# A change to a kernel

A Trainium2 kernel in raw Bass. Each change is traced through the code before it is run; then its result is given, and at the end why.

## The inputs

From the reference program:

~~~python
kernel_name = 'mk_conv_preact_d1_conv_nhwc384_r2_3da043'
_drawn_inputs = setup_inputs
def setup_inputs(seed: int=0):
    np.random.seed(seed)
    _w = jnp.asarray
    def _rec_inputs():
        import jax
        import jax.numpy as jnp
        _gk = jax.random.key(seed)
        x = 0.0001064 + 1 * jax.random.normal(jax.random.fold_in(_gk, 1), (2, 128, 128, 192), jnp.float32)
        return x
    x = _rec_inputs()
    def _L0_conv_setup():
        import jax, jax.numpy as jnp
        import numpy as np
        WINDOW = (1, 5, 20)
        FILL = 1.0
        def box_sum(x, axis, w):
            if w == 1:
                return x
            lo = w // 2
            hi = w - lo - 1
            xm = jnp.moveaxis(x, axis, -1)
            shp = xm.shape
            xr = xm.reshape(-1, 1, shp[-1])
            k = jnp.ones((1, 1, w), x.dtype)
            y = jax.lax.conv_general_dilated(xr, k, window_strides=(1,), padding=[(lo, hi)])
            return jnp.moveaxis(y.reshape(shp), -1, axis)
        key = jax.random.key(seed)
        x = jax.random.normal(key, (2, 128, 128, 192), dtype=jnp.float32)
        return {'x': x}
    _L0_conv_all = _L0_conv_setup()
    _L0_conv_in = {k: v for k, v in _L0_conv_all.items() if k in ()}
    del _L0_conv_all
    return {'x': x}
def setup_inputs(seed=0):
    import zlib
    import numpy as np
    out = dict(_drawn_inputs(seed))
    spreads = {}
    factors = {}
    for name, (base, spread) in spreads.items():
        noise = np.random.default_rng([zlib.crc32(name.encode()), seed]).standard_normal(out[name].shape)
        drawn = base * np.exp(spread * noise) if base else spread * noise
        out[name] = jnp.asarray(drawn.astype(out[name].dtype))
    for name, factor in factors.items():
        out[name] = (out[name] * factor).astype(out[name].dtype)
    return out
~~~

## The kernel

This version passes the check below.

~~~python
from contextlib import ExitStack
import concourse.bass as bass
from concourse import mybir
F32 = mybir.dt.float32
ALU = mybir.AluOpType
ACT = mybir.ActivationFunctionType
AX = mybir.AxisListType
BATCH, ROWS, W, C = 2, 128, 128, 192
GROUPS = 32
GC = C // GROUPS
W_WIN, C_WIN = 5, 20
W_LO = W_WIN // 2
C_LO = C_WIN // 2
C_HI = C_WIN - C_LO - 1
EPS = 1e-5
TINY = 1e-26
PAIR = 2
PCOLS = PAIR * C
CHUNKS = PCOLS // 128
DUO = 2
DROWS = DUO * PAIR
DCOLS = DUO * PCOLS
STEP_DUOS = 2
STEP = STEP_DUOS * DROWS
STEPS = ROWS // STEP
DUOS = ROWS // DROWS
TOTAL = BATCH * DUOS
LAST = TOTAL - 1
SPAN = [(max(128 * j - C_HI, 0), min(128 * (j + 1) + C_LO, PCOLS)) for j in range(CHUNKS)]
SPAN_AT = [sum(b - a for a, b in SPAN[:j]) for j in range(CHUNKS + 1)]
SPANS = SPAN_AT[CHUNKS]
RAW = 14
RAW_DUOS = RAW * STEP_DUOS
FIRST_FILL = RAW_DUOS - 2
SLOTS = RAW + STEPS
HALF = STEPS // 2
XC2_SLOT, S2_SLOT, LATE_SLOTS = HALF, HALF + 2, 2
SUM_SLOT = HALF + 4
FIRST_SUMMED, SUMMED_OF = DUOS + 3, (2, 3)
SUM_RING = 2
PITCH = C + C_LO
REACH = PITCH + C
BLOCKS = (REACH + C_WIN - 1) // C_WIN
LINE = BLOCKS * C_WIN
PADDED = PAIR * PITCH + C_WIN
LOADS = 8
LOAD_STEPS = STEPS // LOADS
LOAD_DUOS = LOAD_STEPS * STEP_DUOS
BOX_AHEAD = 2
SQUARE_AHEAD = 3
CENTRE_AHEAD = 4
SWAPPED = RAW_DUOS - BOX_AHEAD
XC_RING, U_RING, Q_RING, RATIO_RING = 3, 2, 2, 3
LATE_RING = LATE_SLOTS * STEP_DUOS
EARLY_BLOCK = ROWS // LOADS
BLOCK = 32
SPB = BLOCK // STEP
LATE_SETS = ((0, 2), (1, 3))
TRIPLES = (2 * LOADS, 2 * len(LATE_SETS))
COUNT = tuple(ROWS * GC // n for n in TRIPLES)
SET_FROM = (11, 20)
PER_DUO, PER_LATE_DUO = 3, 6
JOIN_AT, MEAN_AT, VAR_AT = 29, 29, 30
EDGES = [(w, W_LO + 1 + min(w, W - 1 - w)) for w in (0, 1, W - 2, W - 1)]
COEFS = 1 + len(EDGES)
def window_ratio_kernel(nc, x, out):
    ctx = ExitStack()
    with ctx:
        sb = lambda name, shape: ctx.enter_context(nc.sbuf_tensor(name, shape, F32))
        ps = lambda name: ctx.enter_context(nc.psum_tensor(name, [128, DUO, 512], F32))
        sem = lambda name: ctx.enter_context(nc.semaphore(name))
        xs = sb("xs", [128, SLOTS * STEP, C])
        xc = sb("xc", [128, XC_RING, DCOLS])
        u = sb("u", [128, U_RING, DCOLS])
        q = sb("q", [128, Q_RING, DCOLS])
        ratio = sb("ratio", [128, RATIO_RING, DCOLS])
        b5 = sb("b5", [128, W])
        b5d = sb("b5d", [128, W])
        b20 = sb("b20", [128, SPANS])
        b20_r = [sb("b20_r", [128, SPANS]), b20]
        mean_c = [sb(f"mean_c{b}", [128, PAIR, C]) for b in range(BATCH)]
        averager = [sb(f"averager{b}", [128, 128]) for b in range(BATCH)]
        c1_row = u[:, 0, 0:W]
        coefs = q[0:1, 1, 0:W]
        offsets = sb("offsets", [128, CHUNKS, COEFS])
        triples = [ratio[:, 0:2, :].rearrange("p a b -> p (a b)").rearrange("p (g t k) -> p g t k", g=GROUPS, k=3),
                   sb("late_triples", [128, GROUPS, TRIPLES[1], 3])]
        late_dev = sb("late_dev", [128, GROUPS, TRIPLES[1]])
        mean_sum = sb("mean_sum", [128, GROUPS])
        dev_sum = sb("dev_sum", [128, GROUPS])
        ssq_c = sb("ssq_c", [128, PAIR, C])
        inv_var = sb("inv_var", [128, CHUNKS])
        S, U, D, N = ps("S"), ps("U"), ps("D"), ps("N")
        means_ps = D[:, 1, 0:6 * GROUPS].rearrange("p (g t k) -> p g t k", g=GROUPS, t=2)
        beside = [N[:, i, PCOLS:512] for i in range(DUO)]
        mean_ps = [D[:, 1, 6 * GROUPS:7 * GROUPS], U[:, 1, PCOLS:PCOLS + GROUPS]]
        var_wide_ps = D[:, 0, 0:CHUNKS * 128].rearrange("p (j w) -> p j w", j=CHUNKS)
        var_ps = [var_wide_ps[:, :, 0], beside[1][:, GROUPS:GROUPS + CHUNKS]]
        dev = [N[:, 0, 0:GROUPS * TRIPLES[0]].rearrange("p (g t) -> p g t", g=GROUPS),
               beside[0].rearrange("p (g t) -> p g t", g=GROUPS)]
        m2_sum = [D[:, 0, CHUNKS * 128:CHUNKS * 128 + GROUPS], beside[1][:, 2 * GROUPS:3 * GROUPS]]
        offsets_wide_ps = N[:, 1, 0:CHUNKS * 128].rearrange("p (j w) -> p j w", j=CHUNKS)
        offsets_ps = offsets_wide_ps[:, :, 0:COEFS]
        sums = xs[:, SUM_SLOT * STEP:(SUM_SLOT + 2) * STEP, :].rearrange("p r c -> p (r c)")
        sizes = (PADDED, PADDED, LINE, PADDED, PCOLS, PCOLS, PCOLS)
        ends = [sum(sizes[:i]) for i in range(len(sizes) + 1)]
        padded_0, padded_1, restart, rising, of_20_0, of_20_1, scale_c = [
            sums[:, a:b] for a, b in zip(ends, ends[1:])]
        padded, of_20 = (padded_0, padded_1), (of_20_0, of_20_1)
        rows_of = lambda line: line[:, 0:PAIR * PITCH].rearrange("p (r c) -> p r c", r=PAIR)[:, :, 0:C]
        squares_ps = U[:, 1, 0:PADDED]
        group_var_ps, newton_ps = beside[1][:, 3 * GROUPS:4 * GROUPS], m2_sum[1]
        loaded0 = [sem(f"loaded0_{j}") for j in range(LOADS)]
        loaded1 = [sem(f"loaded1_{j}") for j in range(len(LATE_SETS))]
        bands_ready = sem("bands_ready")
        b5d_ready = sem("b5d_ready")
        pool_own = sem("pool_own")
        dve_own = sem("dve_own")
        raw_in_psum = sem("raw_in_psum")
        raw_kept = sem("raw_kept")
        edges_ready = sem("edges_ready")
        block_measured = sem("block_measured")
        dev_ready = sem("dev_ready")
        dev_squared = sem("dev_squared")
        mean_sum_ready = sem("mean_sum_ready")
        mean_in_psum = sem("mean_in_psum")
        late_mean_in_psum = sem("late_mean_in_psum")
        offsets_in_psum = sem("offsets_in_psum")
        ssq_ready = sem("ssq_ready")
        var_in_psum = sem("var_in_psum")
        mean_ready = sem("mean_ready")
        b20_ready = sem("b20_ready")
        inv_ready = sem("inv_ready")
        group_var_ready = sem("group_var_ready")
        root_ready = sem("root_ready")
        scale_ready = sem("scale_ready")
        scaled_ready = sem("scaled_ready")
        squares_ready = sem("squares_ready")
        of_20_ready = sem("of_20_ready")
        xc_ready = sem("xc_ready")
        xc2_ready = sem("xc2_ready")
        s_ready = sem("s_ready")
        u_ready = sem("u_ready")
        s2_ready = sem("s2_ready")
        us_ready = sem("us_ready")
        d_ready = sem("d_ready")
        n_ready = sem("n_ready")
        r0_ready = sem("r0_ready")
        q_ready = sem("q_ready")
        t1_ready = sem("t1_ready")
        t2_ready = sem("t2_ready")
        ratio_ready = sem("ratio_ready")
        out_ready = sem("out_ready")
        tail_ready = sem("tail_ready")
        stored = [sem("stored0"), sem("stored1")]
        block = ctx.enter_context(nc.Block())
        def batch(n):
            return n // DUOS
        def is_raw(n):
            return n < RAW_DUOS
        def d_prev(n):
            return n - 2 if n <= SWAPPED else n - 1
        def d_bank(n):
            return S if n < SWAPPED and n % 2 or n == LAST else D
        def n_bank(n):
            return U if n == LAST else N
        def raw_bank(n):
            if n < FIRST_FILL:
                return (S, N)[n % 2]
            return (U, S)[n - FIRST_FILL]
        def raw_bank_free(n):
            return max([k + 1 for k in range(n) if raw_bank(k) is raw_bank(n)], default=0)
        def slot(n):
            t = n % DUOS // STEP_DUOS
            if batch(n) == 0:
                return RAW + t
            return t if t < HALF else RAW + t - HALF
        def summed(n):
            return FIRST_SUMMED <= n < TOTAL and (n - FIRST_SUMMED) % SUMMED_OF[1] < SUMMED_OF[0]
        def nth_summed(n):
            rounds, rest = divmod(n - FIRST_SUMMED, SUMMED_OF[1])
            return rounds * SUMMED_OF[0] + rest
        def nth_duo(k):
            return FIRST_SUMMED + k // SUMMED_OF[0] * SUMMED_OF[1] + k % SUMMED_OF[0]
        def own_pairs(n):
            return 1 if summed(n) else DUO
        def x_rows(n, duos=1):
            first = slot(n) * STEP + n % STEP_DUOS * DROWS
            return xs[:, first:first + duos * DROWS, :]
        def x_flat(n):
            return x_rows(n).rearrange("p r c -> p (r c)")
        def raw_box(n, duos=1):
            flat = xs[:, 0:RAW * STEP, :].rearrange("p r c -> p (r c)")
            return flat[:, n * DCOLS:(n + duos) * DCOLS]
        def late(first, n):
            return raw_box(first * STEP_DUOS + n % LATE_RING)
        def xc_of(n):
            return xc[:, n % XC_RING, :]
        def xc2_of(n):
            return xc_of(n) if is_raw(n) else late(XC2_SLOT, n)
        def s2_of(n):
            return raw_box(n) if is_raw(n) else late(S2_SLOT, n)
        def dram_rows(t, n, duos=1):
            b = batch(n)
            first = (n - b * DUOS) * DROWS
            return t[b, first:first + duos * DROWS, :, :].rearrange("h w c -> w h c")
        def pairs(a):
            return a.rearrange("p (a b) -> p a b", b=PCOLS)
        def in_bank(bank):
            return bank[:, :, 0:PCOLS]
        def wait_loaded1(eng, j):
            eng.wait_ge(loaded1[j], 16 * SPB * len(LATE_SETS[j]))
        @block.sync
        def _(sp):
            def load(n, duos, arrived):
                sp.dma_start(x_rows(n, duos), dram_rows(x, n, duos)).then_inc(arrived, 16)
            def load1(t):
                arrived = next(loaded1[j] for j, blocks in enumerate(LATE_SETS) if t // SPB in blocks)
                load(DUOS + STEP_DUOS * t, STEP_DUOS, arrived)
            def store(t):
                n = STEP_DUOS * t
                if t >= 2:
                    sp.wait_ge(stored[t % 2], 16 * (t // 2))
                sp.wait_ge(out_ready, n + STEP_DUOS)
                sp.dma_start(dram_rows(out, n, STEP_DUOS), x_rows(n, STEP_DUOS)).then_inc(stored[t % 2], 16)
            for j in range(LOADS):
                n, duos = j * LOAD_DUOS, LOAD_DUOS
                sp.dma_start(xs[:, (RAW + j * LOAD_STEPS) * STEP:(RAW + (j + 1) * LOAD_STEPS) * STEP, :],
                             dram_rows(x, n, duos)).then_inc(loaded0[j], 16)
            for t in range(STEPS):
                if t < HALF:
                    sp.wait_ge(n_ready, STEP_DUOS * (t + 1))
                    load1(t)
                if 0 < t <= HALF:
                    sp.wait_ge(stored[(t - 1) % 2], 16 * ((t - 1) // 2 + 1))
                    load1(HALF + t - 1)
                store(t)
            for t in range(STEPS, BATCH * STEPS - 1):
                store(t)
            sp.wait_ge(out_ready, LAST)
            sp.dma_start(dram_rows(out, LAST - 1), x_rows(LAST - 1)).then_inc(stored[1], 16)
            for i in range(DUO):
                first = ROWS - DROWS + i * PAIR
                sp.wait_ge(tail_ready, i + 1)
                sp.dma_start(out[BATCH - 1, first:first + PAIR, :, :].rearrange("h w c -> w h c"),
                             x_rows(LAST)[:, i * PAIR:(i + 1) * PAIR, :]).then_inc(stored[0], 16)
            sp.wait_ge(stored[0], 16 * (BATCH * STEPS // 2 + DUO))
            sp.wait_ge(stored[1], 16 * (BATCH * STEPS // 2))
        @block.gpsimd
        def _(pool):
            own = [0]
            def band(ap, conditions):
                nc.gpsimd.memset(ap, 1.0).then_inc(pool_own, 1)
                own[0] += 1
                for base, channel, pattern in conditions:
                    pool.wait_ge(pool_own, own[0])
                    nc.gpsimd.affine_select(out=ap, in_=ap, compare_op=ALU.is_ge, fill=0.0, base=base,
                                            pattern=pattern, channel_multiplier=channel)\
                      .then_inc(pool_own, 1)
                    own[0] += 1
            def banded(j, r):
                first, end = SPAN[j]
                g0, g1 = max(first, r * C), min(end, (r + 1) * C)
                f0, f1 = max(128 * j, r * C) - 128 * j, min(128 * (j + 1), (r + 1) * C) - 128 * j
                if g0 >= g1 or f0 >= f1:
                    return
                at, cols = SPAN_AT[j] + g0 - first, g1 - g0
                inside = [(g0 - 128 * j + C_HI, -1, [[1, cols]]), (128 * j - g0 + C_LO, 1, [[-1, cols]])]
                row = [(-f0, 1, [[0, cols]])] * (f0 > 0) + [(f1 - 1, -1, [[0, cols]])] * (f1 < 128)
                band(b20[:, at:at + cols], inside + row)
            band(b5[:, :], [(W_LO, -1, [[1, W]]), (W_LO, 1, [[-1, W]])])
            pool.wait_ge(pool_own, own[0])
            nc.gpsimd.memset(averager[0][:, :], 1.0 / (TRIPLES[0] * 128)).then_inc(bands_ready, 1)
            for j in range(CHUNKS):
                for r in range(PAIR):
                    banded(j, r)
            pool.wait_ge(pool_own, own[0])
            nc.gpsimd.memset(averager[1][:, :], 1.0 / (TRIPLES[1] * 128)).then_inc(bands_ready, 1)
            def centre(n):
                b = batch(n)
                m = n - XC_RING
                if m >= 0 and is_raw(m):
                    pool.wait_ge(u_ready, m + 1)
                elif m >= 0:
                    pool.wait_ge(xc2_ready, m + 1)
                    pool.wait_ge(s_ready, m + 1 - RAW_DUOS)
                mean = mean_c[b][:, :, :].rearrange("p r c -> p (r c)").unsqueeze(1).to_broadcast([128, DUO, PCOLS])
                nc.gpsimd.tensor_tensor(pairs(xc[:, n % XC_RING, :]), pairs(x_flat(n)), mean, ALU.subtract)\
                  .then_inc(xc_ready, 1)
            def finish(n):
                pool.wait_ge(ratio_ready, n + 1)
                nc.gpsimd.tensor_tensor(x_flat(n), x_flat(n), ratio[:, n % RATIO_RING, :], ALU.add)\
                  .then_inc(out_ready, 1)
            def normalise(n):
                k = nth_summed(n)
                if k >= SUM_RING:
                    pool.wait_ge(squares_ready, k - SUM_RING + 1)
                else:
                    pool.wait_ge(scale_ready, 1)
                pool.wait_ge(xc_ready, n + 1)
                pair = xc_of(n)[:, PCOLS:2 * PCOLS].rearrange("p (r c) -> p r c", r=PAIR)
                nc.gpsimd.tensor_tensor(rows_of(padded[k % SUM_RING][:, C_LO:PADDED]), pair,
                                        scale_c.rearrange("p (r c) -> p r c", r=PAIR), ALU.mult)\
                  .then_inc(scaled_ready, 1)
            def clear_sums():
                pool.wait_ge(n_ready, RAW_DUOS)
                nc.gpsimd.memset(sums[:, 0:SUM_RING * PADDED], 0.0).then_inc(pool_own, 1)
                nc.gpsimd.memset(restart, 1.0).then_inc(pool_own, 1)
                pool.wait_ge(pool_own, own[0] + 2)
                nc.gpsimd.memset(restart.rearrange("p (a b) -> p a b", b=C_WIN)[:, :, 0], 0.0).then_inc(bands_ready, 1)
            for j in range(LOADS):
                pool.wait_ge(loaded0[j], 16)
            pool.wait_ge(mean_ready, 1)
            for n in range(CENTRE_AHEAD):
                centre(n)
            for n in range(TOTAL - 1):
                m = n + CENTRE_AHEAD
                if m == DUOS:
                    finish(n)
                    clear_sums()
                    for j in range(len(LATE_SETS)):
                        wait_loaded1(pool, j)
                    pool.wait_ge(mean_ready, 2)
                if m < TOTAL:
                    centre(m)
                if summed(m):
                    normalise(m)
                if m != DUOS:
                    finish(n)
        @block.scalar
        def _(act):
            def keep_raw(n):
                act.wait_ge(raw_in_psum, n + 1)
                nc.scalar.activation(pairs(raw_box(n)), in_bank(raw_bank(n)), ACT.Copy).then_inc(raw_kept, 1)
            def square_xc(n):
                act.wait_ge(xc_ready, n + 1)
                if n == RAW_DUOS:
                    act.wait_ge(n_ready, (XC2_SLOT + LATE_SLOTS) * STEP_DUOS)
                if not is_raw(n) and not is_raw(n - LATE_RING):
                    act.wait_ge(u_ready, n - LATE_RING + 1)
                own = own_pairs(n) * PCOLS
                nc.scalar.activation(xc2_of(n)[:, 0:own], xc_of(n)[:, 0:own], ACT.Square).then_inc(xc2_ready, 1)
            def square_line(n):
                k = nth_summed(n)
                act.wait_ge(scaled_ready, k + 1)
                act.wait_ge(us_ready, n)
                if k:
                    act.wait_ge(of_20_ready, k)
                nc.scalar.activation(squares_ps, padded[k % SUM_RING], ACT.Square).then_inc(squares_ready, 1)
            def keep_u(n):
                act.wait_ge(u_ready, n + 1)
                if n >= U_RING:
                    act.wait_ge(d_ready, n - U_RING + 1)
                own = own_pairs(n)
                nc.scalar.activation(pairs(u[:, n % U_RING, :])[:, 0:own, :], in_bank(U)[:, 0:own, :], ACT.Copy)\
                  .then_inc(us_ready, 1)
            def square_s(n):
                if n == RAW_DUOS:
                    act.wait_ge(n_ready, (S2_SLOT + LATE_SLOTS) * STEP_DUOS)
                if not is_raw(n - LATE_RING):
                    act.wait_ge(n_ready, n - LATE_RING + 1)
                act.wait_ge(s_ready, n - RAW_DUOS + 1)
                nc.scalar.activation(pairs(s2_of(n)), in_bank(S), ACT.Square).then_inc(s2_ready, 1)
            def square_raw(t):
                n = STEP_DUOS * t
                act.wait_ge(edges_ready, 1 + (t > 0))
                boxes = pairs(raw_box(n, STEP_DUOS))
                for j in range(CHUNKS):
                    chunk = slice(128 * j, 128 * (j + 1))
                    ins = nc.scalar.activation(boxes[:, :, chunk], boxes[:, :, chunk], ACT.Square,
                                               bias=offsets[:, j, 0:1])
                ins.then_inc(s2_ready, STEP_DUOS)
            def square_box(n):
                if n >= TOTAL:
                    return
                if not is_raw(n):
                    square_s(n)
                elif n % STEP_DUOS == 0:
                    square_raw(n // STEP_DUOS)
            def take_root(n):
                act.wait_ge(d_ready, n + 1)
                if n >= Q_RING:
                    act.wait_ge(t2_ready, n - Q_RING + 1)
                nc.scalar.activation(pairs(q[:, n % Q_RING, :]), in_bank(d_bank(n)), ACT.Abs_reciprocal_sqrt, bias=-TINY)\
                  .then_inc(r0_ready, 1)
            def square_root(n):
                act.wait_ge(r0_ready, n + 1)
                nc.scalar.activation(q[:, n % Q_RING, :], q[:, n % Q_RING, :], ACT.Square).then_inc(q_ready, 1)
            act.wait_ge(b5d_ready, 1)
            nc.scalar.activation(q[:, 0, 0:1], c1_row[:, 0:1], ACT.Abs_reciprocal_sqrt)
            for n in range(FIRST_FILL + 1):
                keep_raw(n)
            act.wait_ge(dev_ready, 1)
            nc.scalar.activation(dev[0], dev[0], ACT.Square).then_inc(dev_squared, 1)
            square_xc(0)
            keep_raw(FIRST_FILL + 1)
            square_xc(1)
            keep_u(0)
            act.wait_ge(inv_ready, 1)
            for j in range(CHUNKS):
                cols = slice(SPAN_AT[j], SPAN_AT[j + 1])
                ins = nc.scalar.activation(b20_r[0][:, cols], b20[:, cols], ACT.Copy, scale=inv_var[:, j:j + 1])
            ins.then_inc(b20_ready, 1)
            square_xc(2)
            square_raw(0)
            for n in range(TOTAL):
                take_root(n)
                square_root(n)
                if n + BOX_AHEAD < TOTAL:
                    keep_u(n + BOX_AHEAD)
                if n + SQUARE_AHEAD < TOTAL:
                    square_xc(n + SQUARE_AHEAD)
                if summed(n + SQUARE_AHEAD):
                    square_line(n + SQUARE_AHEAD)
                square_box(n + BOX_AHEAD)
                if n == VAR_AT:
                    act.wait_ge(group_var_ready, 1)
                    nc.scalar.activation(mean_sum[:, :], dev_sum[:, :], ACT.Abs_reciprocal_sqrt).then_inc(root_ready, 1)
        @block.tensor
        def _(pe):
            def box5(bank, rows, weights, own=DUO):
                for i in range(own):
                    for j in range(CHUNKS):
                        chunk, at = slice(128 * j, 128 * (j + 1)), i * PCOLS + 128 * j
                        mm = nc.tensor.matmul(bank[:, i, chunk], rows[:, at:at + 128], weights[:, :],
                                              start=True, stop=True)
                return mm
            def box20(bank, data, b, own=DUO):
                for i in range(own):
                    for j, (first, end) in enumerate(SPAN):
                        at = i * PCOLS + 128 * j
                        mm = nc.tensor.matmul(bank[:, i, first:end], data[:, at:at + 128],
                                              b20_r[b][:, SPAN_AT[j]:SPAN_AT[j + 1]], start=j == 0,
                                              stop=j == CHUNKS - 1, skip_group_check=True)
                return mm
            def box_raw(n):
                if n % LOAD_DUOS == 0:
                    pe.wait_ge(loaded0[n // LOAD_DUOS], 16)
                if raw_bank_free(n):
                    pe.wait_ge(raw_kept, raw_bank_free(n))
                box5(raw_bank(n), x_flat(n), b5).then_inc(raw_in_psum, 1)
            def box_s(n):
                pe.wait_ge(xc_ready, n + 1)
                if is_raw(n - 1):
                    pe.wait_ge(t1_ready, SWAPPED)
                else:
                    pe.wait_ge(s2_ready, n)
                box5(S, xc_of(n), b5).then_inc(s_ready, 1)
            def box_u(n):
                pe.wait_ge(xc2_ready, n + 1)
                if n:
                    pe.wait_ge(us_ready, n)
                else:
                    pe.wait_ge(raw_kept, FIRST_FILL + 1)
                if n == MEAN_AT + BOX_AHEAD + 1:
                    pe.wait_ge(ssq_ready, 2)
                if summed(n - 1) and not summed(n):
                    pe.wait_ge(of_20_ready, nth_summed(n - 1) + 1)
                box5(U, xc2_of(n), b5d, own_pairs(n)).then_inc(u_ready, 1)
            def sum_d(n):
                pe.wait_ge(us_ready, n + 1)
                if n == LAST:
                    pe.wait_ge(s2_ready, n + 1)
                elif d_prev(n) >= 0:
                    pe.wait_ge(t1_ready, d_prev(n) + 1)
                if n == 1:
                    pe.wait_ge(raw_kept, RAW_DUOS)
                mm = box20(d_bank(n), u[:, n % U_RING, :], batch(n), own_pairs(n))
                if summed(n):
                    k = nth_summed(n)
                    pe.wait_ge(of_20_ready, k + 1)
                    mm = nc.tensor.matmul(d_bank(n)[:, 1, 0:PCOLS], b5d[:, :], of_20[k % SUM_RING], start=True, stop=True)
                mm.then_inc(d_ready, 1)
            def sum_n(n):
                pe.wait_ge(s2_ready, n + 1)
                if n == LAST:
                    pe.wait_ge(us_ready, n + 1)
                elif n:
                    pe.wait_ge(ratio_ready, n)
                else:
                    pe.wait_ge(edges_ready, 2)
                if n == VAR_AT:
                    average_squares(1)
                box20(n_bank(n), s2_of(n), batch(n)).then_inc(n_ready, 1)
            def average_block(j):
                pe.wait_ge(block_measured, j + 1)
                return nc.tensor.matmul(means_ps, averager[0][:, :], triples[0][:, :, 2 * j:2 * j + 2, :],
                                        start=j == 0, stop=j == LOADS - 1)
            def average_late_means():
                pe.wait_ge(us_ready, MEAN_AT + BOX_AHEAD + 1)
                pe.wait_ge(mean_sum_ready, 1)
                return nc.tensor.matmul(mean_ps[1], averager[1][:, :], mean_sum[:, :], start=True, stop=True)
            def average_squares(b):
                pe.wait_ge(ssq_ready, b + 1)
                flat = ssq_c[:, :, :].rearrange("p r c -> p (r c)")
                for j in range(CHUNKS):
                    out, cols = (var_ps[1][:, j:j + 1], 1) if b else (var_wide_ps[:, j, :], 128)
                    mm = nc.tensor.matmul(out, flat[:, 128 * j:128 * (j + 1)], averager[0][:, 0:cols],
                                          start=True, stop=True)
                if b:
                    by_group = ssq_c[:, 0, :].rearrange("p (g c) -> p g c", g=GROUPS)
                    mm = nc.tensor.matmul(group_var_ps, averager[0][:, :], by_group[:, :, 0], start=True, stop=True)
                return mm
            def spread_offsets():
                flat = mean_c[0][:, :, :].rearrange("p r c -> p (r c)")
                for j in range(CHUNKS):
                    mm = nc.tensor.matmul(offsets_wide_ps[:, j, :], flat[0:1, 128 * j:128 * (j + 1)], coefs,
                                          start=True, stop=True)
                return mm
            pe.wait_ge(bands_ready, 1)
            pe.wait_ge(b5d_ready, 1)
            for n in range(FIRST_FILL):
                box_raw(n)
                if n % LOAD_DUOS == LOAD_DUOS - 1 and n > LOAD_DUOS:
                    average_block(n // LOAD_DUOS - 1)
            for j in range(FIRST_FILL // LOAD_DUOS - 1, LOADS):
                mm = average_block(j)
            mm.then_inc(mean_in_psum, 1)
            for n in range(FIRST_FILL, RAW_DUOS):
                box_raw(n)
            pe.wait_ge(raw_kept, FIRST_FILL)
            pe.wait_ge(mean_ready, 1)
            spread_offsets().then_inc(offsets_in_psum, 1)
            box_u(0)
            average_squares(0).then_inc(var_in_psum, 1)
            box_u(1)
            pe.wait_ge(bands_ready, 2)
            for n in range(TOTAL):
                if n == 0 or n == DUOS:
                    pe.wait_ge(b20_ready, batch(n) + 1)
                sum_d(n)
                if n + BOX_AHEAD < TOTAL:
                    box_u(n + BOX_AHEAD)
                sum_n(n)
                if n == MEAN_AT:
                    average_late_means().then_inc(late_mean_in_psum, 1)
                if n + BOX_AHEAD < TOTAL and not is_raw(n + BOX_AHEAD):
                    box_s(n + BOX_AHEAD)
        @block.vector
        def _(dve):
            own = [0]
            def link(ins):
                own[0] += 1
                ins.then_inc(dve_own, 1)
                dve.wait_ge(dve_own, own[0])
            def measure(b, j, g):
                of_group = slice(g * GC, (g + 1) * GC)
                if b:
                    halves = xs[:, 0:2 * RAW * STEP, :].rearrange("p (a r) c -> p a r c", a=2)
                    rows = halves[:, :, BLOCK * j:BLOCK * (j + 1), of_group]
                else:
                    first = RAW * STEP + EARLY_BLOCK * j
                    rows = xs[:, first:first + EARLY_BLOCK, of_group]
                to = triples[b][:, g:g + 1, 2 * j:2 * j + 2, :]
                return nc.vector.bn_stats(to.rearrange("p g a b -> p (g a b)"), rows)
            def sum_m2(b):
                nc.vector.tensor_reduce(m2_sum[b], triples[b][:, :, :, 2], AX.X, ALU.add)
            def spread_mean(b):
                mean_g = mean_ps[b].unsqueeze(2)
                for r in range(PAIR):
                    ins = nc.vector.tensor_copy(mean_c[b][:, r, :].rearrange("p (g c) -> p g c", g=GROUPS),
                                                mean_g.to_broadcast([128, GROUPS, GC]))
                ins.then_inc(mean_ready, 1)
            def deviate(b, to):
                return nc.vector.tensor_tensor(to, triples[b][:, :, :, 1],
                                               mean_ps[b].unsqueeze(2).to_broadcast([128, GROUPS, TRIPLES[b]]),
                                               ALU.subtract)
            def spread_late():
                dve.wait_ge(late_mean_in_psum, 1)
                spread_mean(1)
                deviate(1, late_dev[:, :, :])
                link(deviate(1, dev[1]))
                squares = nc.vector.tensor_tensor(late_dev[:, :, :], late_dev[:, :, :], dev[1], ALU.mult)
                sum_m2(1)
                own[0] += 1
                squares.then_inc(dve_own, 1)
                dve.wait_ge(dve_own, own[0])
                sum_squares(1, late_dev[:, :, :])
            def sum_squares(b, squares):
                by_channel = lambda a: a.unsqueeze(2).to_broadcast([128, GROUPS, GC])
                link(nc.vector.tensor_reduce(dev_sum[:, :], squares, AX.X, ALU.add))
                for r in range(PAIR):
                    ins = nc.vector.scalar_tensor_tensor(ssq_c[:, r, :].rearrange("p (g c) -> p g c", g=GROUPS),
                                                         by_channel(dev_sum[:, :]), float(COUNT[b]),
                                                         by_channel(m2_sum[b]), ALU.mult, ALU.add)
                ins.then_inc(ssq_ready, 1)
            def fold_variance(b):
                link(nc.vector.tensor_scalar(inv_var[:, :], var_ps[b], 1.0 / COUNT[0], EPS, ALU.mult, ALU.add))
                return nc.vector.reciprocal(inv_var[:, :], inv_var[:, :])
            def scale_late_bands():
                link(fold_variance(1))
                for j in range(CHUNKS):
                    cols = slice(SPAN_AT[j], SPAN_AT[j + 1])
                    ins = nc.vector.tensor_scalar(b20[:, cols], b20[:, cols], inv_var[:, j:j + 1], None, ALU.mult)
                ins.then_inc(b20_ready, 1)
                fold_group_variance()
            def fold_group_variance():
                link(nc.vector.tensor_scalar(group_var_ps, group_var_ps, 1.0 / COUNT[0], EPS, ALU.mult, ALU.add))
                nc.vector.tensor_copy(dev_sum[:, :], group_var_ps).then_inc(group_var_ready, 1)
            def spread_scale():
                root = mean_sum[:, :]
                dve.wait_ge(root_ready, 1)
                link(nc.vector.tensor_tensor(newton_ps, group_var_ps, root, ALU.mult))
                link(nc.vector.tensor_tensor(newton_ps, newton_ps, root, ALU.mult))
                link(nc.vector.tensor_scalar(newton_ps, newton_ps, -0.5, 1.5, ALU.mult, ALU.add))
                link(nc.vector.tensor_tensor(root, newton_ps, root, ALU.mult))
                for r in range(PAIR):
                    ins = nc.vector.tensor_copy(scale_c[:, r * C:(r + 1) * C].rearrange("p (g c) -> p g c", g=GROUPS),
                                                root.unsqueeze(2).to_broadcast([128, GROUPS, GC]))
                ins.then_inc(scale_ready, 1)
            def sum_windows(n):
                k = nth_summed(n)
                dve.wait_ge(squares_ready, k + 1)
                if k == 0:
                    dve.wait_ge(bands_ready, 3)
                link(nc.vector.tensor_tensor_scan(rising[:, 0:LINE][:, ::-1], restart, squares_ps[:, 0:LINE][:, ::-1], 0.0,
                                                  ALU.mult, ALU.add))
                before = squares_ps[:, C_WIN - 1:C_WIN - 1 + REACH]
                link(nc.vector.tensor_tensor_scan(before, before, restart[:, 0:REACH], 0.0, ALU.add, ALU.mult))
                if k >= SUM_RING:
                    dve.wait_ge(d_ready, nth_duo(k - SUM_RING) + 1)
                nc.vector.tensor_tensor(of_20[k % SUM_RING].rearrange("p (r c) -> p r c", r=PAIR), rows_of(squares_ps[:, C_WIN - 1:PADDED]),
                                        rows_of(rising), ALU.add).then_inc(of_20_ready, 1)
            def keep_offsets():
                link(nc.vector.tensor_copy(offsets[:, :, :], offsets_ps))
            def mend_edges(n, duos):
                boxes = raw_box(n, duos).rearrange("p (n j w) -> p n j w", j=CHUNKS, w=128)
                half = len(EDGES) // 2
                for first, w in ((1, 0), (1 + half, W - half)):
                    edge = boxes[:, :, :, w:w + half]
                    add = offsets_ps[:, :, first:first + half].unsqueeze(1).to_broadcast([128, duos * DUO, CHUNKS, half])
                    ins = nc.vector.tensor_tensor(edge, edge, add, ALU.add)
                ins.then_inc(edges_ready, 1)
            def quotient(n, behind_t1=None, before_ratio=None):
                if summed(n + 2):
                    sum_windows(n + 2)
                dve.wait_ge(q_ready, n + 1)
                if n >= RATIO_RING:
                    dve.wait_ge(out_ready, n - RATIO_RING + 1)
                t1 = pairs(ratio[:, n % RATIO_RING, :])
                nc.vector.scalar_tensor_tensor(t1, in_bank(d_bank(n)), -TINY, pairs(q[:, n % Q_RING, :]),
                                               ALU.add, ALU.mult).then_inc(t1_ready, 1)
                if behind_t1:
                    behind_t1()
                dve.wait_ge(n_ready, n + 1)
                nc.vector.scalar_tensor_tensor(in_bank(N), in_bank(N), TINY, pairs(q[:, n % Q_RING, :]),
                                               ALU.add, ALU.mult).then_inc(t2_ready, 1)
                if before_ratio:
                    before_ratio()
                dve.wait_ge(t1_ready, n + 1)
                dve.wait_ge(t2_ready, n + 1)
                nc.vector.scalar_tensor_tensor(t1, t1, 2.0, in_bank(N), ALU.add, ALU.mult).then_inc(ratio_ready, 1)
            def finish_last():
                q_of, t1, t2, rows = [pairs(a) for a in (q[:, LAST % Q_RING, :], ratio[:, LAST % RATIO_RING, :])] + [
                    in_bank(n_bank(LAST)), pairs(x_flat(LAST))]
                dve.wait_ge(q_ready, LAST + 1)
                dve.wait_ge(out_ready, LAST - RATIO_RING + 1)
                nc.vector.scalar_tensor_tensor(t1, in_bank(d_bank(LAST)), -TINY, q_of, ALU.add, ALU.mult)\
                  .then_inc(t1_ready, 1)
                dve.wait_ge(n_ready, LAST + 1)
                nc.vector.scalar_tensor_tensor(t2, t2, TINY, q_of, ALU.add, ALU.mult).then_inc(t2_ready, 1)
                dve.wait_ge(t1_ready, LAST + 1)
                dve.wait_ge(t2_ready, LAST + 1)
                for i in range(DUO):
                    link(nc.vector.scalar_tensor_tensor(t2[:, i, :], t1[:, i, :], 2.0, t2[:, i, :], ALU.add, ALU.mult))
                    nc.vector.tensor_tensor(rows[:, i, :], rows[:, i, :], t2[:, i, :], ALU.add).then_inc(tail_ready, 1)
            link(nc.vector.memset(c1_row[:, :], float(W_WIN)))
            for w, c1 in EDGES:
                ins = nc.vector.memset(c1_row[:, w:w + 1], float(c1))
            link(ins)
            link(nc.vector.memset(coefs, 0.0))
            nc.vector.memset(coefs[:, 0:1], -float(W_WIN))
            for i, (_, c1) in enumerate(EDGES):
                ins = nc.vector.memset(coefs[:, 1 + i:2 + i], float(W_WIN - c1))
            link(ins)
            dve.wait_ge(bands_ready, 1)
            nc.vector.scalar_tensor_tensor(b5d[:, :], b5[:, :], -1.0, c1_row[:, :], ALU.mult, ALU.mult)\
              .then_inc(b5d_ready, 1)
            for j in range(LOADS):
                dve.wait_ge(loaded0[j], 16)
                for g in range(GROUPS):
                    ins = measure(0, j, g)
                ins.then_inc(block_measured, 1)
            dve.wait_ge(block_measured, LOADS)
            dve.wait_ge(mean_in_psum, 1)
            dve.wait_ge(raw_kept, FIRST_FILL)
            link(nc.vector.tensor_reduce(mean_ps[0], means_ps[:, :, :, 1], AX.X, ALU.add))
            spread_mean(0)
            deviate(0, dev[0]).then_inc(dev_ready, 1)
            sum_m2(0)
            dve.wait_ge(dev_squared, 1)
            sum_squares(0, dev[0])
            dve.wait_ge(offsets_in_psum, 1)
            keep_offsets()
            dve.wait_ge(bands_ready, 2)
            dve.wait_ge(var_in_psum, 1)
            fold_variance(0).then_inc(inv_ready, 1)
            mend_edges(0, STEP_DUOS)
            dve.wait_ge(u_ready, 2)
            nc.vector.tensor_copy(pairs(u[:, 1, :]), in_bank(U)).then_inc(us_ready, 1)
            dve.wait_ge(raw_kept, RAW_DUOS)
            mend_edges(STEP_DUOS, RAW_DUOS - STEP_DUOS)
            unmeasured = [(j, g) for j in range(len(LATE_SETS)) for g in range(GROUPS)]
            for n in range(TOTAL - 1):
                if n == JOIN_AT:
                    for j, g in unmeasured:
                        ins = measure(1, j, g)
                    unmeasured = []
                    link(ins)
                    nc.vector.tensor_reduce(mean_sum[:, :], triples[1][:, :, :, 1], AX.X, ALU.add)\
                      .then_inc(mean_sum_ready, 1)
                quotient(n, behind_t1=spread_late if n == MEAN_AT else None,
                         before_ratio=scale_late_bands if n == VAR_AT else spread_scale if n == VAR_AT + 1 else None)
                for j in range(len(LATE_SETS)):
                    if n == SET_FROM[j]:
                        wait_loaded1(dve, j)
                arrived = [(j, g) for j, g in unmeasured if n >= SET_FROM[j]]
                for j, g in arrived[:PER_DUO if n < SWAPPED else PER_LATE_DUO]:
                    ins = measure(1, j, g)
                    unmeasured.remove((j, g))
            finish_last()
def kernel(x):
    import numpy as np
    import concourse.bacc as bacc
    from concourse.bass_utils import run_bass_kernel_spmd
    nc = bacc.Bacc("TRN2", target_bir_lowering=False, num_devices=1, dynamic_dma_scratch_size=1024)
    x = np.ascontiguousarray(x)
    x_dram = nc.dram_tensor("x", x.shape, F32, kind="ExternalInput").ap()
    out_dram = nc.dram_tensor("out", x.shape, F32, kind="ExternalOutput").ap()
    window_ratio_kernel(nc, x_dram, out_dram)
    r = run_bass_kernel_spmd(nc, [{"x": x}], core_ids=[0])
    return r.results[0]["out"]
~~~

## The check

Each version is built for the chip and then run in the instruction-level simulator with its race detector on. The run must end, and the outputs must be finite and agree with the reference within bounds. A version can fail by a data race, a semaphore race, a deadlock, NaN or inf, wrong values, a read of memory that it has not written, or a refusal by the build. The simulator fills memory that was never written with NaN and refuses most reads of bytes that still belong to an earlier tile. The race detector takes semaphore waits and drains, with what follows from them, as order. Queue order serves between TensorE's matmuls and transposes, except in the row-tile case below; on another engine it does not order a compute instruction's write after an earlier compute instruction's read, whatever the distance. It also counts as data races, when nothing orders them, two engines on one PSUM bank and 32-partition quadrant, reads included; two matmuls from different row tiles of one tiling mode into one bank and quadrant; and two Pool instructions in which different Q7 cores both read or both write the same 16 partitions, the cores being counted from each operand's start partition. A wait on an engine's compute instruction covers its earlier compute instructions. Most reads of SBUF or PSUM bytes last written under another tensor's name are refused, padding included.

## Change 1, to the kernel above

~~~diff
--- before.py
+++ after.py
@@ -35,8 +35,8 @@
 SLOTS = RAW + STEPS
 HALF = STEPS // 2
 XC2_SLOT, S2_SLOT, LATE_SLOTS = HALF, HALF + 2, 2
-SUM_SLOT = HALF + 4
-FIRST_SUMMED, SUMMED_OF = DUOS + 3, (2, 3)
+SUM_SLOT, MORE_SLOT = HALF + 4, RAW + HALF
+FIRST_SUMMED = DUOS + 3
 SUM_RING = 2
 PITCH = C + C_LO
 REACH = PITCH + C
@@ -102,11 +102,12 @@
         offsets_wide_ps = N[:, 1, 0:CHUNKS * 128].rearrange("p (j w) -> p j w", j=CHUNKS)
         offsets_ps = offsets_wide_ps[:, :, 0:COEFS]
         sums = xs[:, SUM_SLOT * STEP:(SUM_SLOT + 2) * STEP, :].rearrange("p r c -> p (r c)")
-        sizes = (PADDED, PADDED, LINE, PADDED, PCOLS, PCOLS, PCOLS)
-        ends = [sum(sizes[:i]) for i in range(len(sizes) + 1)]
-        padded_0, padded_1, restart, rising, of_20_0, of_20_1, scale_c = [
-            sums[:, a:b] for a, b in zip(ends, ends[1:])]
-        padded, of_20 = (padded_0, padded_1), (of_20_0, of_20_1)
+        cut = lambda line, *sizes: [line[:, sum(sizes[:i]):sum(sizes[:i + 1])] for i in range(len(sizes))]
+        padded_0, padded_1, restart, end_0, end_1, head_0, head_1 = cut(
+            sums, PADDED, PADDED, LINE, PADDED, PADDED, PADDED, PADDED)
+        more_sums = xs[:, MORE_SLOT * STEP:(MORE_SLOT + 1) * STEP, :].rearrange("p r c -> p (r c)")
+        of_20_0, of_20_1, scale_c = cut(more_sums, PCOLS, PCOLS, PCOLS)
+        padded, ends, heads, of_20 = (padded_0, padded_1), (end_0, end_1), (head_0, head_1), (of_20_0, of_20_1)
         rows_of = lambda line: line[:, 0:PAIR * PITCH].rearrange("p (r c) -> p r c", r=PAIR)[:, :, 0:C]
         squares_ps = U[:, 1, 0:PADDED]
         group_var_ps, newton_ps = beside[1][:, 3 * GROUPS:4 * GROUPS], m2_sum[1]
@@ -136,7 +137,9 @@
         scale_ready = sem("scale_ready")
         scaled_ready = sem("scaled_ready")
         squares_ready = sem("squares_ready")
+        scanned = sem("scanned")
         of_20_ready = sem("of_20_ready")
+        added = [sem(f"added{i}") for i in range(RATIO_RING)]
         xc_ready = sem("xc_ready")
         xc2_ready = sem("xc2_ready")
         s_ready = sem("s_ready")
@@ -176,14 +179,17 @@
                 return RAW + t
             return t if t < HALF else RAW + t - HALF
         def summed(n):
-            return FIRST_SUMMED <= n < TOTAL and (n - FIRST_SUMMED) % SUMMED_OF[1] < SUMMED_OF[0]
+            return FIRST_SUMMED <= n < TOTAL
         def nth_summed(n):
-            rounds, rest = divmod(n - FIRST_SUMMED, SUMMED_OF[1])
-            return rounds * SUMMED_OF[0] + rest
-        def nth_duo(k):
-            return FIRST_SUMMED + k // SUMMED_OF[0] * SUMMED_OF[1] + k % SUMMED_OF[0]
+            return n - FIRST_SUMMED
+        def accumulated(n):
+            return DUOS <= n < TOTAL - STEP_DUOS
         def own_pairs(n):
             return 1 if summed(n) else DUO
+        def added_at(n):
+            return 16 * ((n - DUOS) // RATIO_RING + 1)
+        def wait_added(eng, n):
+            eng.wait_ge(added[(n - DUOS) % RATIO_RING], added_at(n))
         def x_rows(n, duos=1):
             first = slot(n) * STEP + n % STEP_DUOS * DROWS
             return xs[:, first:first + duos * DROWS, :]
@@ -221,7 +227,12 @@
                 n = STEP_DUOS * t
                 if t >= 2:
                     sp.wait_ge(stored[t % 2], 16 * (t // 2))
-                sp.wait_ge(out_ready, n + STEP_DUOS)
+                if accumulated(n):
+                    sp.wait_ge(t1_ready, min(n + STEP_DUOS + RATIO_RING, TOTAL))
+                    if n + STEP_DUOS + RATIO_RING > TOTAL:
+                        wait_added(sp, n + STEP_DUOS - 1)
+                else:
+                    sp.wait_ge(out_ready, n + STEP_DUOS)
                 sp.dma_start(dram_rows(out, n, STEP_DUOS), x_rows(n, STEP_DUOS)).then_inc(stored[t % 2], 16)
             for j in range(LOADS):
                 n, duos = j * LOAD_DUOS, LOAD_DUOS
@@ -237,7 +248,7 @@
                 store(t)
             for t in range(STEPS, BATCH * STEPS - 1):
                 store(t)
-            sp.wait_ge(out_ready, LAST)
+            sp.wait_ge(out_ready, DUOS + 1)
             sp.dma_start(dram_rows(out, LAST - 1), x_rows(LAST - 1)).then_inc(stored[1], 16)
             for i in range(DUO):
                 first = ROWS - DROWS + i * PAIR
@@ -289,6 +300,9 @@
                   .then_inc(xc_ready, 1)
             def finish(n):
                 pool.wait_ge(ratio_ready, n + 1)
+                if accumulated(n):
+                    pool.dma_start(x_flat(n), ratio[:, n % RATIO_RING, :], accum_op=ALU.add).then_inc(added[(n - DUOS) % RATIO_RING], 16)
+                    return
                 nc.gpsimd.tensor_tensor(x_flat(n), x_flat(n), ratio[:, n % RATIO_RING, :], ALU.add)\
                   .then_inc(out_ready, 1)
             def normalise(n):
@@ -302,6 +316,13 @@
                 nc.gpsimd.tensor_tensor(rows_of(padded[k % SUM_RING][:, C_LO:PADDED]), pair,
                                         scale_c.rearrange("p (r c) -> p r c", r=PAIR), ALU.mult)\
                   .then_inc(scaled_ready, 1)
+            def add_sums(n):
+                k = nth_summed(n)
+                pool.wait_ge(scanned, k + 1)
+                if k >= SUM_RING:
+                    pool.wait_ge(d_ready, n - SUM_RING + 1)
+                nc.gpsimd.tensor_tensor(of_20[k % SUM_RING].rearrange("p (r c) -> p r c", r=PAIR), rows_of(heads[k % SUM_RING]),
+                                        rows_of(ends[k % SUM_RING]), ALU.add).then_inc(of_20_ready, 1)
             def clear_sums():
                 pool.wait_ge(n_ready, RAW_DUOS)
                 nc.gpsimd.memset(sums[:, 0:SUM_RING * PADDED], 0.0).then_inc(pool_own, 1)
@@ -325,6 +346,8 @@
                     centre(m)
                 if summed(m):
                     normalise(m)
+                if summed(n + BOX_AHEAD):
+                    add_sums(n + BOX_AHEAD)
                 if m != DUOS:
                     finish(n)
         @block.scalar
@@ -345,7 +368,7 @@
                 act.wait_ge(scaled_ready, k + 1)
                 act.wait_ge(us_ready, n)
                 if k:
-                    act.wait_ge(of_20_ready, k)
+                    act.wait_ge(scanned, k)
                 nc.scalar.activation(squares_ps, padded[k % SUM_RING], ACT.Square).then_inc(squares_ready, 1)
             def keep_u(n):
                 act.wait_ge(u_ready, n + 1)
@@ -454,8 +477,6 @@
                     pe.wait_ge(raw_kept, FIRST_FILL + 1)
                 if n == MEAN_AT + BOX_AHEAD + 1:
                     pe.wait_ge(ssq_ready, 2)
-                if summed(n - 1) and not summed(n):
-                    pe.wait_ge(of_20_ready, nth_summed(n - 1) + 1)
                 box5(U, xc2_of(n), b5d, own_pairs(n)).then_inc(u_ready, 1)
             def sum_d(n):
                 pe.wait_ge(us_ready, n + 1)
@@ -604,6 +625,7 @@
                 link(nc.vector.tensor_tensor(newton_ps, newton_ps, root, ALU.mult))
                 link(nc.vector.tensor_scalar(newton_ps, newton_ps, -0.5, 1.5, ALU.mult, ALU.add))
                 link(nc.vector.tensor_tensor(root, newton_ps, root, ALU.mult))
+                dve.wait_ge(stored[0], 16 * (HALF // 2 + 1))
                 for r in range(PAIR):
                     ins = nc.vector.tensor_copy(scale_c[:, r * C:(r + 1) * C].rearrange("p (g c) -> p g c", g=GROUPS),
                                                 root.unsqueeze(2).to_broadcast([128, GROUPS, GC]))
@@ -613,14 +635,13 @@
                 dve.wait_ge(squares_ready, k + 1)
                 if k == 0:
                     dve.wait_ge(bands_ready, 3)
-                link(nc.vector.tensor_tensor_scan(rising[:, 0:LINE][:, ::-1], restart, squares_ps[:, 0:LINE][:, ::-1], 0.0,
-                                                  ALU.mult, ALU.add))
-                before = squares_ps[:, C_WIN - 1:C_WIN - 1 + REACH]
-                link(nc.vector.tensor_tensor_scan(before, before, restart[:, 0:REACH], 0.0, ALU.add, ALU.mult))
                 if k >= SUM_RING:
-                    dve.wait_ge(d_ready, nth_duo(k - SUM_RING) + 1)
-                nc.vector.tensor_tensor(of_20[k % SUM_RING].rearrange("p (r c) -> p r c", r=PAIR), rows_of(squares_ps[:, C_WIN - 1:PADDED]),
-                                        rows_of(rising), ALU.add).then_inc(of_20_ready, 1)
+                    dve.wait_ge(of_20_ready, k - SUM_RING + 1)
+                end, head = ends[k % SUM_RING], heads[k % SUM_RING]
+                nc.vector.tensor_tensor_scan(end[:, 0:LINE][:, ::-1], restart, squares_ps[:, 0:LINE][:, ::-1], 0.0,
+                                             ALU.mult, ALU.add)
+                nc.vector.tensor_tensor_scan(head[:, 0:REACH], squares_ps[:, C_WIN - 1:C_WIN - 1 + REACH],
+                                             restart[:, 0:REACH], 0.0, ALU.add, ALU.mult).then_inc(scanned, 1)
             def keep_offsets():
                 link(nc.vector.tensor_copy(offsets[:, :, :], offsets_ps))
             def mend_edges(n, duos):
@@ -631,12 +652,17 @@
                     add = offsets_ps[:, :, first:first + half].unsqueeze(1).to_broadcast([128, duos * DUO, CHUNKS, half])
                     ins = nc.vector.tensor_tensor(edge, edge, add, ALU.add)
                 ins.then_inc(edges_ready, 1)
+            def wait_kept(n):
+                if accumulated(n):
+                    wait_added(dve, n)
+                else:
+                    dve.wait_ge(out_ready, n + 1)
             def quotient(n, behind_t1=None, before_ratio=None):
                 if summed(n + 2):
                     sum_windows(n + 2)
                 dve.wait_ge(q_ready, n + 1)
                 if n >= RATIO_RING:
-                    dve.wait_ge(out_ready, n - RATIO_RING + 1)
+                    wait_kept(n - RATIO_RING)
                 t1 = pairs(ratio[:, n % RATIO_RING, :])
                 nc.vector.scalar_tensor_tensor(t1, in_bank(d_bank(n)), -TINY, pairs(q[:, n % Q_RING, :]),
                                                ALU.add, ALU.mult).then_inc(t1_ready, 1)
@@ -654,7 +680,7 @@
                 q_of, t1, t2, rows = [pairs(a) for a in (q[:, LAST % Q_RING, :], ratio[:, LAST % RATIO_RING, :])] + [
                     in_bank(n_bank(LAST)), pairs(x_flat(LAST))]
                 dve.wait_ge(q_ready, LAST + 1)
-                dve.wait_ge(out_ready, LAST - RATIO_RING + 1)
+                wait_kept(LAST - RATIO_RING)
                 nc.vector.scalar_tensor_tensor(t1, in_bank(d_bank(LAST)), -TINY, q_of, ALU.add, ALU.mult)\
                   .then_inc(t1_ready, 1)
                 dve.wait_ge(n_ready, LAST + 1)
~~~

### Trace

1. The diff, hunk by hunk.
 - Constants: `MORE_SLOT = RAW + HALF` = 22; `SUMMED_OF` goes.
 - Buffers: `sums` (slots 12, 13) is cut into padded, restart, two `ends` and two `heads`; `of_20` and `scale_c` move to slot 22.
 - Semaphores: `scanned` and `added[0..2]` are new.
 - Helpers: `summed` now holds for all of 35..63; `accumulated` holds for 32..61.
 - SP: the batch 1 stores wait on `t1_ready`, and duo 62's on `out_ready` 33.
 - Pool: `finish` becomes an accumulating DMA for 32..61, and `add_sums` is new.
 - ACT: `square_line` waits on `scanned`.
 - PE: the `box_u` wait on `of_20_ready` goes.
 - DVE: `spread_scale` waits for stored[0], the scans write SBUF, and `wait_kept` guards `ratio`.

2. Sizes. PITCH = 202, PADDED = 424, REACH = 394, LINE = 400. The cut of `sums` asks for 6*424 + 400 = 2944 columns, while two slots hold 2*8*192 = 3072. So `head_1` is 2520:2944, inside the two slots. The scan writes `head[:, 0:REACH]`, ending at 2914. `rows_of` takes `line[:, 0:PAIR * PITCH]`, 404 wide, ending at 2924. `more_sums` has 1536 columns and needs 1152.

3. Who owns slot 22? Batch 1 uses slots 0..7 and 14..21. `measure(1)` reaches slots 0..7 and 14..21 only. Slot 22 belongs to batch 0 duos 16, 17, stored by store(8). stored[0] after stores 0, 2, 4, 6, 8 is 80, and `16 * (HALF // 2 + 1)` = 80. Could store(10) fill it early? SP waits stored[0] >= 80 before issuing it, so only store 8 can meet the wait. Store(8) needs `out_ready` 18, long before quotient(31), so the wait cannot hang. Pool's first `of_20` write follows `scanned`, incremented after that DVE wait.

4. Are unwritten bytes read? The end scan writes 0:400, the head scan 0:394; `rows_of` reads 0:192 and 202:394 of each. All are written. The arithmetic is the former one: the head held at `squares_ps[19:]` now sits at head[0:]. Each scan has one PSUM and one SBUF input, and `add_sums` on Pool touches only SBUF. The removed `link` guarded an in-place overwrite; both scans now only read `squares_ps` and write disjoint bytes.

5. Rings. `ends`/`heads`[k%2]: DVE waits `of_20_ready` k-1, which is add_sums k-2, its last reader. Pool waits `scanned` k+1; the increment on the second scan covers the first. `of_20`[k%2]: Pool waits `d_ready` n-1, which is sum_d(n-2), its last reader. `squares_ps`: ACT waits `scanned` k, so both DVE reads are over before the overwrite. The old contents of slots 12, 13 were last read by PE before `n_ready` 28, and DVE at quotient(33) has passed `n_ready` 33.

6. With every duo summed, Pool reads xc pair 1 in normalise(n) and overwrites it in centre(n+3). Queue order would not serve for this write after read. Before centre(38), normalise(37) waited `squares_ready` 1, whose ACT instruction waited `scaled_ready` 1. The same distance holds for centre(63): normalise(62) waited duo 60's square. Closed.

7. U bank 1 without the removed wait. `box_u` for 35..63 writes only pair 0, and square_line(35) waits `us_ready` 35, past keep_u(34). The remaining PE writer is sum_n(63) into U. sum_d(63) waited `of_20_ready` 29, which follows `scanned` 29. The scans are done before PE writes.

8. Deadlock, middle trip n = 40. DVE quotient(40) needs square_line(42) (ACT trip 39) and add_sums(40) (Pool trip 38). Pool trip 38 needs scanned duo 40 (start of quotient(38)), d of 38, and squares of duo 40 (ACT trip 37). PE sum_d(38) needs of_20 of 38, from Pool trip 36. ACT trip 39 needs scaled 42 (Pool trip 38, ahead of its finish) and scanned 41 (quotient(39)). Every edge points back.
 First trip: Pool trip 31 needs `scale_ready` from quotient(31), whose ratio slot needs only finish(28). Pool trip 33 runs add_sums(35) on quotient(33)'s scans. Last: trip 61 runs add_sums(63).

9. The accumulating DMA. It adds, is issued from Pool, has fp32 on both sides, 768 elements per partition, and SBUF on both ends; by the Trainium skill's DMA page accumulate belongs to SWDGE. That page warns that an accumulate beside another access of the same bytes loses data. x(n) is written only by its load, which Pool waited for, and read by centre(n), whose `xc_ready` leads through s, s2 and n to `ratio_ready`. DVE's measures precede `ratio_ready` too. The different DMAs touch different x bytes.
 The descriptor scratch is 1024. The 128-partition shape gives about nine write descriptors per engine, and at most three transfers are outstanding. How the builder treats that size is not shown.

10. Can DMAs share an `added` semaphore in flight? n and n+3 share one. finish(n+3) waits ratio(n+3), whose t1 waited `wait_kept(n)`. So the later DMA starts only after all 16 arrived, and an intermediate count cannot pass. Duo 32 gives added[0] >= 16 and 35 gives 32; quotient(62) waits duo 59: added[0] >= 160, from 10 DMAs. finish_last waits duo 60: added[1] >= 160. quotient(34) waits `out_ready` 32 for duo 31.

11. Stores. n = 32 waits `t1_ready` 37: duos 35 and 36 waited kept(32) and kept(33). n = 58 waits 63: duo 62 waited kept(59). n = 60 waits 64, covering kept(60), plus added[2] >= 160 for duo 61, whose count is 34..61 = 10. Duo 62 is the 33rd `out_ready`, matching `DUOS + 1`. The final stored totals stay 288 and 256.

12. Weighing. No race, cycle or wrong count was found. The riskiest new access is the SP store reading x after the accumulating DMA; it closes on `wait_kept(n - RATIO_RING)` ahead of t1, with `wait_added(sp, n + STEP_DUOS - 1)` at the end. What remains is builder treatment of Pool DMA with the small scratch. The forecast is a pass.

Verdict before the run: it passes the check (chance of passing: 77 in 100).

### Result

The version passed the check. It also gave the right result on a Trainium2 chip.

## Why change 1 passed

A near version failed with a semaphore race:

~~~text
SemaphoreRace: Pool (I-426) increments semaphore 136:added0 from 16 to 32 and is not ordered after SP (I-140)'s wait for it >= 16, which can be met by Pool (I-406) (incremented it to 16) and also by this update: on hardware the wait may pass after either.
~~~

From that version to this one (the hunks that bear on the fault; 2 others are left out):

~~~diff
--- before.py
+++ after.py
@@ -140,5 +140,5 @@
         scanned = sem("scanned")
         of_20_ready = sem("of_20_ready")
-        added = [sem("added0"), sem("added1")]
+        added = [sem(f"added{i}") for i in range(RATIO_RING)]
         xc_ready = sem("xc_ready")
         xc2_ready = sem("xc2_ready")
@@ -188,5 +188,7 @@
             return 1 if summed(n) else DUO
         def added_at(n):
-            return 16 * ((n - DUOS) // 2 + 1)
+            return 16 * ((n - DUOS) // RATIO_RING + 1)
+        def wait_added(eng, n):
+            eng.wait_ge(added[(n - DUOS) % RATIO_RING], added_at(n))
         def x_rows(n, duos=1):
             first = slot(n) * STEP + n % STEP_DUOS * DROWS
@@ -227,6 +229,7 @@
                     sp.wait_ge(stored[t % 2], 16 * (t // 2))
                 if accumulated(n):
-                    for m in range(n, n + STEP_DUOS):
-                        sp.wait_ge(added[m % 2], added_at(m))
+                    sp.wait_ge(t1_ready, min(n + STEP_DUOS + RATIO_RING, TOTAL))
+                    if n + STEP_DUOS + RATIO_RING > TOTAL:
+                        wait_added(sp, n + STEP_DUOS - 1)
                 else:
                     sp.wait_ge(out_ready, n + STEP_DUOS)
@@ -299,5 +302,5 @@
                 pool.wait_ge(ratio_ready, n + 1)
                 if accumulated(n):
-                    pool.dma_start(x_flat(n), ratio[:, n % RATIO_RING, :], accum_op=ALU.add).then_inc(added[n % 2], 16)
+                    pool.dma_start(x_flat(n), ratio[:, n % RATIO_RING, :], accum_op=ALU.add).then_inc(added[(n - DUOS) % RATIO_RING], 16)
                     return
                 nc.gpsimd.tensor_tensor(x_flat(n), x_flat(n), ratio[:, n % RATIO_RING, :], ALU.add)\
@@ -650,7 +653,7 @@
                     ins = nc.vector.tensor_tensor(edge, edge, add, ALU.add)
                 ins.then_inc(edges_ready, 1)
-            def wait_added(n):
+            def wait_kept(n):
                 if accumulated(n):
-                    dve.wait_ge(added[n % 2], added_at(n))
+                    wait_added(dve, n)
                 else:
                     dve.wait_ge(out_ready, n + 1)
~~~

The place most easily broken is the completion count of the accumulating DMAs, which change 1 introduces. Duos n and n+3 share one `added` semaphore. Pool issues the later DMA after `ratio_ready`, and t1 of n+3 came after `wait_kept(n - RATIO_RING)`, so the earlier DMA's full 16 had arrived and the DVE wait had passed. SP never waits on an intermediate count. `sp.wait_ge(t1_ready, min(n + STEP_DUOS + RATIO_RING, TOTAL))` inherits DVE's waits, and the one direct wait, duo 61 at 160 on `added[2]`, has no increment after it.

The near version used two semaphores over a ratio ring of three, and SP waited on them itself. Duo 34's DMA raised `added0` from 16 to 32 with nothing ordering it after SP's wait for 16, nor after duo 32's completion. The message names this Pool increment and SP wait; that they are duos 34 and 32 follows from `added[n % 2]`. DVE's waits there look exposed likewise (likely; the message does not name them).

The rule behind the message: another increment that can meet a wait must be ordered after it, or after the increments that the wait counts. The Trainium skill's DMA page gives the chip's reason: two in-flight DMAs sharing a semaphore can fill each other's count, before either has fully landed.

The trace in hindsight. Step 10 decided it, by showing that the DMA of n+3 starts only after duo n's full count; step 11 carried this to SP through `t1_ready`. Step 11 traced the data order but did not ask whether another increment can meet SP's direct `added` wait; the near version's message names such a wait. Its counts still close that: duo 61 is the tenth and last DMA on its semaphore. Step 9's doubt about the scratch of 1024 rested on unseen builder code. The build, the simulator run and the correct chip run settle it for these shapes.

To carry over. When per-step DMAs rotate over semaphores and a later DMA's increment can meet a wait for an earlier one, check that the next DMA on the same semaphore can be issued only after the earlier DMA's full count has arrived, or after every waiter, on each engine, has passed. A rotation shorter than the buffer ring that gates issue can leave two in flight on one count.
